# A change to a kernel

A Trainium2 kernel in Tile for eight cores. Each change is traced through the code before it is run; then its result is given, and at the end why.

## The inputs

From the reference program:

~~~python
kernel_name = 'mk_conv_preact_d2_conv_nhwc768_r4_8c146f'
_drawn_inputs = setup_float32
def setup_float32(seed: int=0):
    np.random.seed(seed)
    _w = jnp.asarray
    def _rec_inputs():
        import jax
        import jax.numpy as jnp
        _gk = jax.random.key(0)
        x = -0.0001538 + 1 * jax.random.normal(jax.random.fold_in(_gk, 1), (8, 32, 32, 192), jnp.float32)
        return x
    x = _rec_inputs()
    def _L0_conv_setup():
        import jax, jax.numpy as jnp
        import numpy as np
        DIM = 192
        NUM_HEADS = 12
        key = jax.random.key(0)
        k1, k2, k3 = jax.random.split(key, 3)
        x = jax.random.normal(k1, (8, 32, 32, DIM), dtype=jnp.float32)
        lim_qkv = float(np.sqrt(6.0 / (DIM + 3 * DIM)))
        lim_o = float(np.sqrt(6.0 / (DIM + DIM)))
        w_qkv = jax.random.uniform(k2, (DIM, 3 * DIM), jnp.float32, -lim_qkv, lim_qkv)
        w_o = jax.random.uniform(k3, (DIM, DIM), jnp.float32, -lim_o, lim_o)
        return {'x': x, 'w_qkv': w_qkv, 'w_o': w_o}
    _L0_conv_all = _L0_conv_setup()
    _L0_conv_in = {k: v for k, v in _L0_conv_all.items() if k in ('w_qkv', 'w_o')}
    del _L0_conv_all
    def _L1_conv_setup():
        import jax, jax.numpy as jnp
        import numpy as np
        DIM = 192
        NUM_BLOCKS = 4
        BLOCK = DIM // NUM_BLOCKS
        SCALE = 0.02
        def _block_mul(t, w):
            return jnp.einsum('...bd,bdk->...bk', t, w)
        key = jax.random.key(0)
        ks = jax.random.split(key, 7)
        x = jax.random.normal(ks[0], (8, 16, 16, DIM), dtype=jnp.float32)
        w1 = SCALE * jax.random.normal(ks[1], (2, NUM_BLOCKS, BLOCK, BLOCK), dtype=jnp.float32)
        b1 = SCALE * jax.random.normal(ks[2], (2, NUM_BLOCKS, BLOCK), dtype=jnp.float32)
        w2 = SCALE * jax.random.normal(ks[3], (2, NUM_BLOCKS, BLOCK, BLOCK), dtype=jnp.float32)
        b2 = SCALE * jax.random.normal(ks[4], (2, NUM_BLOCKS, BLOCK), dtype=jnp.float32)
        lim = 1.0 / np.sqrt(DIM)
        bias_w = jax.random.uniform(ks[5], (DIM, DIM), minval=-lim, maxval=lim, dtype=jnp.float32)
        bias_b = jax.random.uniform(ks[6], (DIM,), minval=-lim, maxval=lim, dtype=jnp.float32)
        return {'x': x, 'w1': w1, 'b1': b1, 'w2': w2, 'b2': b2, 'bias_w': bias_w, 'bias_b': bias_b}
    _L1_conv_all = _L1_conv_setup()
    _L1_conv_in = {k: v for k, v in _L1_conv_all.items() if k in ('w1', 'b1', 'w2', 'b2', 'bias_w', 'bias_b')}
    del _L1_conv_all
    return {'x': x, 'L0_conv_w_qkv': _L0_conv_in['w_qkv'], 'L0_conv_w_o': _L0_conv_in['w_o'], 'L1_conv_w1': _L1_conv_in['w1'], 'L1_conv_b1': _L1_conv_in['b1'], 'L1_conv_w2': _L1_conv_in['w2'], 'L1_conv_b2': _L1_conv_in['b2'], 'L1_conv_bias_w': _L1_conv_in['bias_w'], 'L1_conv_bias_b': _L1_conv_in['bias_b']}
def setup_float32(seed=0):
    import zlib
    import numpy as np
    out = dict(_drawn_inputs(seed))
    spreads = {}
    factors = {'L1_conv_w1': 3.392, 'L1_conv_b1': 8.0, 'L1_conv_w2': 2.739}
    for name, (base, spread) in spreads.items():
        noise = np.random.default_rng([zlib.crc32(name.encode()), seed]).standard_normal(out[name].shape)
        drawn = base * np.exp(spread * noise) if base else spread * noise
        out[name] = jnp.asarray(drawn.astype(out[name].dtype))
    for name, factor in factors.items():
        out[name] = (out[name] * factor).astype(out[name].dtype)
    return out
def setup_inputs():
    return {k: jnp.asarray(v).astype(jnp.bfloat16) for k, v in setup_float32(0).items()}
~~~

## The kernel

This version passes the check below.

~~~python
from collections import deque
import contextlib
import ml_dtypes
import numpy as np
import concourse.bass as bass
import concourse.tile as tile
from concourse import mybir
from concourse.libnrt import PhysicalAddress, get_dma_mask_from_physical, logical_to_physical_core_id
BF = mybir.dt.bfloat16
F32 = mybir.dt.float32
U32 = mybir.dt.uint32
ACT = mybir.ActivationFunctionType
ALU = mybir.AluOpType
RG = [list(range(8))]
PIECES = [(0, 0, 0, 64), (0, 0, 64, 128), (0, 1, 0, 128), (1, 0, 0, 128), (1, 1, 0, 64), (1, 1, 64, 128)]
SAFE = 240.0
def input_shard_spec():
    return {"x": (("core_a", "core_b", "hbm"), None, None, None)}
def _consts():
    p = np.arange(128)[:, None]
    a = np.arange(4)[None, :]
    tok = p * 4 + a
    h, w = tok // 32, tok % 32
    ke = np.arange(272)
    kh = np.concatenate([2 * (ke // 17), 2 * (ke // 17) + 1])
    kw = np.concatenate([ke % 17, ke % 17])
    th = 2 * np.pi * ((h[:, :, None] * kh + w[:, :, None] * kw) % 32) / 32.0
    fwd = np.concatenate([np.cos(th), -np.sin(th)], axis=2) / 32.0
    c = np.where((kw == 0) | (kw == 16), 1.0, 2.0) / 32.0
    thi = th.transpose(2, 1, 0).reshape(544, 512)
    ire = c[:, None] * np.cos(thi)
    iim = -c[:, None] * np.sin(thi)
    inv = np.zeros((128, 10, 512))
    for par in range(2):
        o = 272 * par
        for j in range(2):
            inv[:, 4 * par + j] = ire[o + j * 128:o + (j + 1) * 128]
            inv[:, 4 * par + 2 + j] = iim[o + j * 128:o + (j + 1) * 128]
        inv[64 * par:64 * par + 16, 8 + par] = ire[o + 256:o + 272]
        inv[64 * par + 32:64 * par + 48, 8 + par] = iim[o + 256:o + 272]
    bf = ml_dtypes.bfloat16
    g = np.kron(np.eye(16), np.ones((6, 6)) / 6144.0).astype(np.float32)
    blk = np.zeros((128, 6), np.float32)
    blk[:, 0:4] = np.kron(np.eye(4), np.ones((32, 1)))
    blk[0, 4] = blk[32, 4] = blk[64, 5] = blk[96, 5] = 1 / 6144.0
    return fwd.astype(bf), inv.astype(bf), g, blk
def kernel(tc, ins, outs):
    nc = tc.nc
    x = ins["x"]
    out = outs[0]
    fwd_np, inv_np, g_np, blk_np = _consts()
    fwd_d = nc.inline_tensor(fwd_np, name="c_fwd")
    inv_d = nc.inline_tensor(inv_np, name="c_inv")
    g_d = nc.inline_tensor(g_np, name="c_g")
    blk_d = nc.inline_tensor(blk_np, name="c_blk")
    V, S, P, T = nc.vector, nc.scalar, nc.gpsimd, nc.tensor
    W, NCH = 256, 4
    with contextlib.ExitStack() as es:
        es.enter_context(tc.manual_schedule(engines={mybir.EngineType.PE, mybir.EngineType.SP}))
        cst = es.enter_context(tc.sbuf_pool(name="cst", bufs=1))
        ppool = es.enter_context(tc.sbuf_pool(name="pp", bufs=8))
        wk = es.enter_context(tc.sbuf_pool(name="wk", bufs=2))
        dq = es.enter_context(tc.tile_pool(name="dq", bufs=1, space=bass.MemoryType.DRAM))
        xs = cst.tile([128, 2, 2, 2, 192], BF, name="xs")
        xv = x[:, :, :, :].flatten().rearrange("(s p a c) -> p s a c", s=2, p=128, a=4)
        for h, eng in ((0, nc.sync), (1, nc.scalar)):
            eng.dma_start(out=xs[:, h].rearrange("p s a c -> p s (a c)"), in_=xv[:, :, 2 * h:2 * h + 2].rearrange("p s a c -> p s (a c)"))
        def of_u(t, u):
            return t[:, u // 4, u % 2, (u // 2) % 2, :]
        warm = cst.tile([128, 512], BF, name="warm")
        V.memset(warm[:].bitcast(U32), 0)
        ident = cst.tile([128, 128], BF, name="ident")
        P.memset(ident[:], 1.0)
        P.affine_select(ident[:], ident[:], pattern=[[-1, 128]], compare_op=ALU.is_equal, fill=0.0, base=0, channel_multiplier=1)
        wqkv = cst.tile([96, 2, 576], BF, name="wqkv")
        nc.scalar.dma_start(out=wqkv[:], in_=ins["L0_conv_w_qkv"][:, :].rearrange("(a p) n -> p a n", p=96))
        blk = cst.tile([128, 6], F32, name="blk")
        nc.sync.dma_start(out=blk[:], in_=blk_d[:, :])
        gm = cst.tile([96, 96], F32, name="gm")
        nc.sync.dma_start(out=gm[:], in_=g_d[:, :])
        wo = cst.tile([96, 2, 192], BF, name="wo")
        nc.sync.dma_start(out=wo[:], in_=ins["L0_conv_w_o"][:, :].rearrange("(a p) n -> p a n", p=96))
        bw = cst.tile([96, 2, 192], BF, name="bw")
        nc.sync.dma_start(out=bw[:], in_=ins["L1_conv_bias_w"][:, :].rearrange("(a p) n -> p a n", p=96))
        w1bd = cst.tile([96, 2, 3, 96], BF, name="w1bd")
        w2bd = cst.tile([96, 2, 2, 96], BF, name="w2bd")
        wqp = cst.tile([96, 2, 12, 32], BF, name="wqp")
        wkp = cst.tile([96, 2, 12, 32], BF, name="wkp")
        V.memset(wkp[:].bitcast(U32), 0)
        V.memset(wqp[:].bitcast(U32), 0)
        ones = cst.tile([128, 32], BF, name="ones")
        V.memset(ones[:], 1.0)
        P.memset(w1bd[:].bitcast(U32), 0)
        P.memset(w2bd[:].bitcast(U32), 0)
        for hf in range(2):
            for b in range(2):
                sl = slice(48 * b, 48 * b + 48)
                nc.sync.dma_start(out=w1bd[sl, hf, 0:2, sl], in_=ins["L1_conv_w1"][:, 2 * hf + b, :, :].rearrange("r d k -> d r k"))
                nc.sync.dma_start(out=w2bd[sl, hf, :, sl], in_=ins["L1_conv_w2"][:, 2 * hf + b, :, :].rearrange("r d k -> d r k"))
        b1 = cst.tile([96, 2, 2], BF, name="b1")
        b2c = cst.tile([96, 2, 2], BF, name="b2c")
        for hf in range(2):
            nc.sync.dma_start(out=b1[:, :, hf:hf + 1], in_=ins["L1_conv_b1"][:, 2 * hf:2 * hf + 2, :].rearrange("r b k -> (b k) r").unsqueeze(2))
            nc.sync.dma_start(out=b2c[:, :, hf:hf + 1], in_=ins["L1_conv_b2"][:, 2 * hf:2 * hf + 2, :].rearrange("r b k -> (b k) r").unsqueeze(2))
        brow = cst.tile([97, 2, 2, 96], BF, name="brow")
        nc.sync.dma_start(out=brow[96:97, :, :, :], in_=ins["L1_conv_b2"][:, :, :].rearrange("r (h b) k -> h r (b k)", h=2).unsqueeze(0))
        bbrow = cst.tile([97, 192], BF, name="bbrow")
        nc.sync.dma_start(out=bbrow[96:97, :], in_=ins["L1_conv_bias_b"][:].unsqueeze(0))
        fwd = cst.tile([128, 4, 1088], BF, name="fwd")
        inv = cst.tile([128, 10, 512], BF, name="inv")
        for t in range(0, 4, 2):
            nc.sync.dma_start(out=fwd[:, t:t + 2, :], in_=fwd_d[:, t:t + 2, :])
        nc.sync.dma_start(out=inv[:], in_=inv_d[:, :, :])
        pid = nc.sync.partition_id()
        for hf in range(2):
            P.tensor_copy(wkp[:, hf, :, 0:16], wqkv[:, hf, 192:384].rearrange("p (h d) -> p h d", h=12))
        for hf in range(2):
            P.tensor_copy(wqp[:, hf, :, 0:16], wqkv[:, hf, 0:192].rearrange("p (h d) -> p h d", h=12))
        vaug = cst.tile([128, 8, 12, 17], BF, name="vaug")
        V.memset(vaug[:, :, :, 16:17], 1.0)
        mhalf = cst.tile([96, 2], F32, name="mhalf")
        P.memset(mhalf[:], -0.5)
        xT = cst.tile([96, 2, 1024], BF, name="xT")
        xn = cst.tile([96, 2, 1024], BF, name="xn")
        qT = cst.tile([128, 3, 1024], BF, name="qT")
        kT = cst.tile([128, 3, 1024], BF, name="kT")
        ats = [cst.tile([128, 2, 192], BF, name=f"at{c}") for c in range(NCH)]
        x1 = cst.tile([128, 8, 192], BF, name="x1")
        x1T = cst.tile([97, 2, 1024], BF, name="x1T")
        r1 = cst.tile([97, 2, 560], BF, name="r1")
        i1 = cst.tile([96, 2, 560], BF, name="i1")
        sums = cst.tile([96, 2, 2, NCH], F32, name="sums")
        def rstd_from(mean, ex2, name):
            var = wk.tile([96, 2], F32, name=f"var{name}", bufs=1)
            for hf in range(2):
                V.scalar_tensor_tensor(var[:, hf:hf + 1], mean[:, hf:hf + 1], mean[:, hf:hf + 1], ex2[:, hf:hf + 1], ALU.mult, ALU.subtract, reverse1=True)
            V.tensor_scalar(var[:], var[:], 0.0, 1e-5, ALU.max, ALU.add)
            rs = wk.tile([96, 2], F32, name=f"rs{name}", bufs=1)
            anchor["pow"] = P.tensor_tensor(rs[:], var[:], mhalf[:], ALU.pow)
            return rs
        anchor = {}
        def later(ins, name):
            tc.add_manual_dep(ins.ins, anchor[name].ins.name, mybir.DependencyInfo(mybir.DependencyClass.NoSync, mybir.DependencyReason.SCHED_ONLY))
        def qk_proj(dst, wp, g, c0, c1, ps, eng):
            n = c1 - c0
            for hf in range(2):
                T.matmul(ps[:, 0:n], wp[:, hf, 4 * g:4 * g + 4, :].rearrange("p h d -> p (h d)"), xn[:, hf, c0:c1], start=hf == 0, stop=hf == 1)
            if eng == 0:
                V.tensor_copy(dst[:, g, c0:c1], ps[:, 0:n])
            else:
                S.copy(dst[:, g, c0:c1], ps[:, 0:n])
        with tc.psum_pool(name="ps0", bufs=1) as ps0:
            tcols = (0, 256, 512, 1024)
            xTp = [ps0.tile([96, 2, tcols[i + 1] - tcols[i]], BF, name=f"xTp{i}") for i in range(3)]
            xsq = wk.tile([128, 2, 2, 2, 192], BF, name="xsq", bufs=1)
            for h in range(2):
                V.tensor_tensor(xsq[:, h], xs[:, h], xs[:, h], ALU.mult)
            sp = ps0.tile([128, 192], F32, name="sp")
            def col_sums(k, h):
                for a in range(2):
                    for s in range(2):
                        q = 2 * k + s
                        T.matmul(sp[32 * q:32 * q + 32, :], ones[:], (xs, xsq)[k][:, h, s, a, :], start=(h, a) == (0, 0), stop=(h, a) == (1, 1), tile_position=(0, 32 * q), skip_group_check=True)
            def tr(u):
                i = min(u // 2, 2)
                o = u * 128 - tcols[i]
                for hf in range(2):
                    T.transpose(xTp[i][:, hf, o:o + 128], of_u(xs, u)[:, hf * 96:(hf + 1) * 96], ident[:])
            col_sums(0, 0)
            tr(0)
            col_sums(0, 1)
            col_sums(1, 0)
            col_sums(1, 1)
            red = wk.tile([128, 32], F32, name="red", bufs=1)
            V.tensor_reduce(red[:], sp[:].rearrange("p (g c) -> p g c", c=6), mybir.AxisListType.X, ALU.add)
            redx = wk.tile([128, 32, 6], F32, name="redx", bufs=1)
            V.tensor_copy(redx[:], red[:].unsqueeze(2).broadcast_to([128, 32, 6]))
            tr(1)
            S.copy(xT[:, :, 0:256], xTp[0][:])
            tr(2)
            tr(3)
            S.copy(xT[:, :, 256:512], xTp[1][:])
            gp = ps0.tile([96, 2, 2], F32, name="gp")
            for hf in range(2):
                T.matmul(gp[:, hf, :], redx[:, 16 * hf:16 * hf + 16, :].rearrange("p g c -> p (g c)"), blk[:, 4:6], start=True, stop=True)
            for u in range(4, 8):
                tr(u)
            for hf in range(2):
                S.copy(xT[:, hf, 512:1024], xTp[2][:, hf, :])
            gs1 = wk.tile([96, 2, 2], F32, name="gs1", bufs=1)
            V.tensor_copy(gs1[:], gp[:])
            rs1 = rstd_from(gs1[:, :, 0], gs1[:, :, 1], "1")
            def normalize(c0, c1):
                return [V.tensor_scalar(xn[:, hf, c0:c1], xT[:, hf, c0:c1], gs1[:, hf, 0:1], rs1[:, hf:hf + 1], ALU.subtract, ALU.mult) for hf in range(2)]
            normalize(0, 256)
            kq = [ps0.tile([128, 256], F32, name=f"kq{i}") for i in range(2)]
            for hf in range(2):
                for i, w in enumerate((wkp, wqp)):
                    T.matmul(kq[i][:], w[:, hf, 0:4, :].rearrange("p h d -> p (h d)"), xn[:, hf, 0:256], start=hf == 0, stop=hf == 1)
            anchor["k"] = V.tensor_copy(kT[:, 0, 0:256], kq[0][:])
            S.copy(qT[:, 0, 0:256], kq[1][:])
            for c0, c1 in ((256, 512), (512, 1024)):
                for ins in normalize(c0, c1):
                    later(ins, "k")
        rcv, ys = {}, []
        setup = [P.memset(x1T[96:97, :, :].bitcast(U32), 0x3F803F80), P.memset(r1[0:96, :, 544:560], 0.0),
                 P.memset(r1[96:97, :, :].bitcast(U32), 0x3F803F80), P.memset(i1[:, :, 544:560], 0.0)]
        for h in range(2):
            ys.append(cst.tile([128, 2, 2, 192], BF, name=f"y{h}"))
            for s in range(2):
                rcv[h, s] = cst.tile([128, 7, 2, 192], BF, name=f"rcv{h}{s}")
                setup.append(P.memset(rcv[h, s][:].bitcast(U32), 0))
        for ins in setup:
            later(ins, "pow")
        part = cst.tile([96, 2, 4, 272], F32, name="part")
        pbf = cst.tile([96, 2, 4, 272], BF, name="pbf")
        xf = cst.tile([96, 2, 4, 272], BF, name="xf")
        w2cr = cst.tile([97, 2, 192], BF, name="w2cr")
        w2ci = cst.tile([96, 2, 192], BF, name="w2ci")
        bwT = cst.tile([96, 2, 192], BF, name="bwT")
        b1f = cst.tile([96, 2, 2], F32, name="b1f")
        psA = es.enter_context(tc.psum_pool(name="psA", bufs=1, reuse_waits="tile"))
        psM = es.enter_context(tc.psum_pool(name="psM", bufs=1, reuse_waits="tile"))
        def mbank(k):
            pool, tag = ((psM, "m"), (psA, "av"))[k]
            return pool.tile([128, 512], F32, name="mb", tag=tag)
        def v_proj(tp, k):
            ps = mbank(k)[:, 0:384].rearrange("p (t n) -> p t n", t=2)
            for i in range(2):
                t = 2 * tp + i
                for hf in range(2):
                    T.matmul(ps[:, i, :], xn[:, hf, t * 128:(t + 1) * 128], wqkv[:, hf, 384:576], start=hf == 0, stop=hf == 1)
            V.tensor_copy(vaug[:, 2 * tp:2 * tp + 2, :, 0:16], ps.rearrange("p t (h d) -> p t h d", h=12))
        def setup_w2(hf):
            def run():
                tp = psM.tile([96, 2, 96], BF, name="w2t", tag="m")
                for r in range(2):
                    T.transpose(tp[:, r, :], w2bd[:, hf, r, :], ident[0:96, 0:96])
                w2t = wk.tile([96, 2, 96], BF, name="w2ts", bufs=2)
                V.tensor_copy(w2t[:], tp[:])
                setup_state[hf] = w2t
            def run2():
                w2t = setup_state[hf]
                pp = psM.tile([97, 3, 96], F32, name="w2p", tag="m")
                T.matmul(pp[0:96, 0, :], w2t[:, 0, :], w2bd[:, hf, 1, :], start=True, stop=True)
                T.matmul(pp[0:96, 1, :], w2t[:, 1, :], w2bd[:, hf, 1, :], start=True, stop=True)
                T.matmul(pp[96:97, 2, :], b2c[:, 0, hf:hf + 1], w2bd[:, hf, 1, :], start=True, stop=True)
                later(V.tensor_copy(w2cr[0:96, hf, 0:96], w2bd[:, hf, 0, :]), "k")
                V.tensor_copy(w2cr[0:96, hf, 96:192], pp[0:96, 0, :])
                later(V.tensor_scalar(w2ci[:, hf, 0:96], w2bd[:, hf, 1, :], -1.0, None, ALU.mult), "k")
                V.tensor_tensor(w2ci[:, hf, 96:192], w2bd[:, hf, 0, :], pp[0:96, 1, :], ALU.subtract)
                later(V.tensor_copy(w2cr[96:97, hf, 0:96], brow[96:97, hf, 0, :]), "k")
                V.tensor_tensor(w2cr[96:97, hf, 96:192], pp[96:97, 2, :], brow[96:97, hf, 1, :], ALU.add)
            return [run, run2]
        setup_state = {}
        def setup_misc():
            later(V.tensor_scalar(w1bd[:, :, 2, :], w1bd[:, :, 1, :], -1.0, None, ALU.mult), "k")
            later(V.tensor_copy(b1f[:], b1[:]), "k")
            bp = psM.tile([96, 2, 192], BF, name="bwt", tag="m")
            for ci in range(2):
                for oi in range(2):
                    T.transpose(bp[:, ci, oi * 96:(oi + 1) * 96], bw[:, oi, ci * 96:(ci + 1) * 96], ident[0:96, 0:96])
            V.tensor_copy(bwT[:], bp[:])
        order = [(c, g) for g in range(3) for c in (0, 1)] + [(c, g) for c in (2, 3) for g in range(3)]
        qkmax = cst.tile([128, 2, 3, 4], F32, name="qkmax")
        guard = {}
        def guard_abs(i, t, g, h, after):
            ins = V.tensor_reduce(qkmax[:, i, g, h:h + 1], t[:, g, h * 256:(h + 1) * 256], mybir.AxisListType.X, ALU.max, apply_absolute_value=True)
            tc.add_manual_dep(ins.ins, after.ins.name, mybir.DependencyInfo(mybir.DependencyClass.NoSync, mybir.DependencyReason.SCHED_ONLY))
        def guard_flag():
            qk = wk.tile([128, 2, 3], F32, name="qk", bufs=1)
            V.tensor_reduce(qk[:], qkmax[:], mybir.AxisListType.X, ALU.max)
            bnd = wk.tile([128, 3], F32, name="bnd", bufs=1)
            V.tensor_tensor(bnd[:], qk[:, 0, :], qk[:, 1, :], ALU.mult)
            bp = mbank(0)
            for g in range(3):
                T.matmul(bp[0:1, 4 * g:4 * g + 4], bnd[:, g:g + 1], blk[:, 0:4], start=True, stop=True)
            top = wk.tile([1, 1], F32, name="top", bufs=1)
            V.tensor_reduce(top[:], bp[0:1, 0:12], mybir.AxisListType.X, ALU.max)
            flag = wk.tile([1, 1], U32, name="flag", bufs=1)
            V.tensor_scalar(flag[:], top[:], SAFE, None, ALU.is_le)
            guard["safe"] = nc.values_load(flag[0:1, 0:1], min_val=0, max_val=1, skip_runtime_bounds_check_because="a comparison gives 0 or 1")
        banks = [(c, g, kp, j) for c, g in order for kp in range(4) for j in range(4)]
        tiles = [banks[i:i + 3] for i in range(0, len(banks), 3)]
        NT = len(tiles)
        ptiles = {}
        avp = {}
        fills = deque()
        credit = [0]
        def fill(cost, fn):
            fills.append((cost, fn))
        def run_fill():
            if fills and credit[0] >= fills[0][0]:
                cost, fn = fills.popleft()
                credit[0] -= cost
                fn()
        def post_norm(c, g, av):
            rc = wk.tile([128, 2, 4, 1], F32, name="rc")
            V.reciprocal(rc[:], av[:, :, :, 16:17])
            o = ats[c][:, :, 64 * g:64 * g + 64].rearrange("p q (j d) -> p q j d", j=4)
            V.tensor_tensor(o, av[:, :, :, 0:16], rc[:].broadcast_to([128, 2, 4, 16]), ALU.mult)
        def post_tr(c, at):
            atp = psM.tile([96, 2, W], BF, name="atp", tag="m")
            for hf in range(2):
                for q in range(2):
                    T.transpose(atp[:, hf, q * 128:(q + 1) * 128], at[:, q, hf * 96:(hf + 1) * 96], ident[:])
            aT = wk.tile([96, 2, W], BF, name="aT")
            V.tensor_copy(aT[:], atp[:])
            return aT
        def post_x1(c, aT, q, k=0):
            xp = mbank(k)[:, 0:192]
            for hf in range(2):
                T.matmul(xp, aT[:, hf, q * 128:(q + 1) * 128], wo[:, hf, :], start=hf == 0, stop=hf == 1)
            V.tensor_tensor(x1[:, 2 * c + q, :], xp, of_u(xs, 2 * c + q), ALU.add)
        def post_xeo(c):
            xeo = wk.tile([128, 2, 192], BF, name="xeo")
            V.tensor_tensor(xeo[:, 0, :], x1[:, 2 * c, :], x1[:, 2 * c + 1, :], ALU.add)
            V.tensor_tensor(xeo[:, 1, :], x1[:, 2 * c, :], x1[:, 2 * c + 1, :], ALU.subtract)
            return xeo
        def post_x1T(c, aT, oh, k=0):
            xtp = mbank(k)[0:96, 0:W]
            for hf in range(2):
                T.matmul(xtp, wo[:, hf, oh * 96:(oh + 1) * 96], aT[:, hf, :], start=hf == 0, stop=hf == 1)
            cs = slice(c * W, (c + 1) * W)
            V.scalar_tensor_tensor(x1T[0:96, oh, cs], xtp, 0.0, xT[:, oh, cs], ALU.add, ALU.add, accum_out=sums[:, oh, 0, c:c + 1])
            sq = wk.tile([96, W], BF, name="sqs")
            if c == NCH - 1:
                S.activation(sq[:], x1T[0:96, oh, cs], ACT.Square, accum_out=sums[:, oh, 1, c:c + 1])
            else:
                V.scalar_tensor_tensor(sq[:], x1T[0:96, oh, cs], 0.0, x1T[0:96, oh, cs], ALU.add, ALU.mult, accum_out=sums[:, oh, 1, c:c + 1])
        def post_dft(cs, xeos, hf, f):
            dp = psM.tile([96, 272], F32, name="dp", tag="m")
            for n, (c, xeo) in enumerate(zip(cs, xeos)):
                T.matmul(dp[:], xeo[:, f % 2, hf * 96:(hf + 1) * 96], fwd[:, c, f * 272:(f + 1) * 272], start=n == 0, stop=n == len(cs) - 1)
            if cs[0] == 0:
                V.tensor_copy(part[:, hf, f, :], dp[:])
            else:
                V.tensor_tensor(pbf[:, hf, f, :], dp[:], part[:, hf, f, :], ALU.add)
        xeos = {}
        def queue_post(c, at):
            st = xeos[c] = {}
            fill(430, lambda: st.update(aT=post_tr(c, at)))
            fill(320, lambda: post_x1(c, st["aT"], 0))
            fill(320, lambda: (post_x1(c, st["aT"], 1), st.update(xeo=post_xeo(c))))
            fill(430, lambda: post_x1T(c, st["aT"], 0))
            fill(430, lambda: post_x1T(c, st["aT"], 1))
            if c == 0:
                return
            cs = (0, 1) if c == 1 else (c,)
            for hf in range(2):
                for f in range(4):
                    fill(230 * len(cs), lambda hf=hf, f=f: post_dft(cs, [xeos[k]["xeo"] for k in cs], hf, f))
        psS = es.enter_context(tc.psum_pool(name="psS", bufs=1, reuse_waits="tile"))
        big = psS.tile([128, 6, 512], F32, name="big")
        if True:
            def emit_scores(i):
                ps = big[:, 3 * (i % 2):3 * (i % 2) + 3, :]
                for k in range(2):
                    for b, (c, g, kp, j) in enumerate(tiles[i]):
                        r = slice(32 * j, 32 * j + 16)
                        kt = 2 * kp + k
                        T.matmul(ps[:, b, k * W:(k + 1) * W], kT[r, g, kt * 128:(kt + 1) * 128], qT[r, g, c * W:(c + 1) * W], start=True, stop=True, tile_position=(32 * j, 0))
                pt = ppool.tile([128, 3, 2, W], BF, name="pt", tag="pt")
                S.activation(pt[:].rearrange("p a k w -> p (a k w)"), ps.rearrange("p a w -> p (a w)"), ACT.Exp, scale=0.25)
                ptiles[i] = pt
            def emit_av(unit):
                i, b, (c, g, kp, j) = unit
                if (kp, j) == (0, 0):
                    avp[c, g] = mbank(1)[:, 0:136].rearrange("p (q h d) -> p q h d", q=2, h=4)
                for k in range(2):
                    for q in range(2):
                        last["mm"] = T.matmul(avp[c, g][:, q, j, :], ptiles[i][:, b, k, q * 128:(q + 1) * 128], vaug[:, 2 * kp + k, 4 * g + j, :],
                                 start=(kp, j, k, q) == (0, 0, 0, 0), stop=(kp, j, k, q) == (3, 3, 1, 1), skip_group_check=True)
                if (kp, j) == (3, 3) and (c, g) != order[-1]:
                    post_norm(c, g, avp[c, g])
                    if g == 2 and c < NCH - 1:
                        queue_post(c, ats[c])
                    return False
                return True
            def safe_attention():
                q_d = dq.tile([12, 8, 16, 128], BF, name="q_d")
                k_d = dq.tile([12, 16, 1024], BF, name="k_d")
                v_d = dq.tile([12, 8, 128, 17], BF, name="v_d")
                a_d = dq.tile([12, 8, 128, 16], BF, name="a_d")
                for h in range(12):
                    r = slice(32 * (h % 4), 32 * (h % 4) + 16)
                    nc.sync.dma_start(out=q_d[h].rearrange("u d t -> d u t"), in_=qT[r, h // 4, :].rearrange("d (u t) -> d u t", u=8))
                    nc.sync.dma_start(out=k_d[h], in_=kT[r, h // 4, :])
                    nc.sync.dma_start(out=v_d[h].rearrange("u t d -> t u d"), in_=vaug[:, :, h, :])
                kh = wk.tile([16, 1024], BF, name="kh", bufs=1)
                vh = wk.tile([128, 8, 17], BF, name="vh", bufs=1)
                qh = wk.tile([16, 128], BF, name="qh", bufs=1)
                with tc.For_i(0, 12) as h:
                    nc.sync.dma_start(out=kh[:], in_=k_d[bass.ds(h, 1)].rearrange("o d t -> (o d) t"))
                    nc.sync.dma_start(out=vh[:], in_=v_d[bass.ds(h, 1)].rearrange("o u t d -> t (o u) d"))
                    with tc.For_i(0, 8) as u:
                        nc.sync.dma_start(out=qh[:], in_=q_d[bass.ds(h, 1), bass.ds(u, 1)].rearrange("o z d t -> (o z d) t"))
                        ps = big[:, 0:2, :]
                        for k in range(2):
                            T.matmul(ps[:, k, :], qh[:], kh[:, k * 512:(k + 1) * 512], start=True, stop=True)
                        nmx = wk.tile([128, 1], F32, name="nmx")
                        V.tensor_reduce(nmx[:], ps[:, 0:2, :].rearrange("p a w -> p (a w)"), mybir.AxisListType.X, ALU.max)
                        V.tensor_scalar(nmx[:], nmx[:], -0.25, None, ALU.mult)
                        pe = wk.tile([128, 1024], BF, name="pe", bufs=1)
                        S.activation(pe[:], ps[:, 0:2, :].rearrange("p a w -> p (a w)"), ACT.Exp, scale=0.25, bias=nmx[:])
                        tp = big[:, 3, :].bitcast(BF)
                        for kt in range(8):
                            T.transpose(tp[:, kt * 128:(kt + 1) * 128], pe[:, kt * 128:(kt + 1) * 128], ident[:])
                        pT = wk.tile([128, 1024], BF, name="pT", bufs=1)
                        V.tensor_copy(pT[:], tp)
                        av = mbank(0)
                        for kt in range(8):
                            T.matmul(av[:, 0:17], pT[:, kt * 128:(kt + 1) * 128], vh[:, kt, :], start=kt == 0, stop=kt == 7)
                        ri = wk.tile([128, 1], F32, name="ri")
                        V.reciprocal(ri[:], av[:, 16:17])
                        oh = wk.tile([128, 16], BF, name="oh")
                        V.tensor_scalar(oh[:], av[:, 0:16], ri[:], None, ALU.mult)
                        nc.sync.dma_start(out=a_d[bass.ds(h, 1), bass.ds(u, 1)].rearrange("o z t d -> (o z t) d"), in_=oh[:])
                for c in range(NCH):
                    for q in range(2):
                        nc.sync.dma_start(out=ats[c][:, q, :].rearrange("t (h d) -> t h d", h=12), in_=a_d[:, 2 * c + q, :, :].rearrange("h t d -> t h d"))
                for c in range(NCH - 1):
                    queue_post(c, ats[c])
                while fills:
                    fills.popleft()[1]()
                c, g = order[-1]
                V.tensor_copy(avp[c, g][:, :, :, 0:16], ats[c][:, :, 64 * g:64 * g + 64].rearrange("p q (j d) -> p q j d", j=4))
                V.memset(avp[c, g][:, :, :, 16:17], 1.0)
            early = {
                0: [lambda: qk_proj(kT, wkp, 0, 256, 512, mbank(0), 0), lambda: v_proj(0, 1)],
                1: [lambda: qk_proj(kT, wkp, 0, 512, 768, mbank(0), 0), lambda: v_proj(1, 1)],
                2: [lambda: qk_proj(kT, wkp, 0, 768, 1024, mbank(0), 0), lambda: v_proj(2, 1)],
                3: [lambda: qk_proj(qT, wqp, 0, 256, 512, mbank(0), 0), lambda: v_proj(3, 1)],
            }
            def queue_proj(d, w, g, c0, c1):
                for o in range(c0, c1, 256):
                    fill(430, lambda o=o: qk_proj(d, w, g, o, o + 256, mbank(0), 0))
            for g in (1, 2):
                queue_proj(qT, wqp, g, 0, 512)
                queue_proj(kT, wkp, g, 0, 1024)
            for g in range(3):
                queue_proj(qT, wqp, g, 512, 1024)
            fill(430, setup_misc)
            last = {}
            riders = deque((i, t, g, h) for i, t in enumerate((qT, kT)) for g in range(3) for h in range(4))
            for hf in range(2):
                for fn in setup_w2(hf):
                    fill(250, fn)
            avq = deque()
            for i in range(NT):
                emit_scores(i)
                avq.extend((i, b, u) for b, u in enumerate(tiles[i]))
                for fn in early.get(i, []):
                    fn()
                if i >= 4:
                    credit[0] = min(credit[0] + 470, 1000)
                    n = 0
                    while avq and avq[0][0] <= i - 2 and n < 4:
                        n += 1
                        if not emit_av(avq.popleft()):
                            break
                    run_fill()
                    if i >= 23 and riders:
                        guard_abs(*riders.popleft(), last["mm"])
                        if not riders:
                            fills.appendleft((100, guard_flag))
            while fills:
                fills.popleft()[1]()
            while avq:
                emit_av(avq.popleft())
            with tc.If(guard["safe"] == 0, name="guard"):
                safe_attention()
            post_norm(*order[-1], avp[order[-1]])
        n_bank = [0]
        def tbank():
            n_bank[0] += 1
            return big[:, (n_bank[0] - 1) % 6, :]
        c = NCH - 1
        dps = {}
        pieces = [(hf, f) for f in (0, 2, 1, 3) for hf in range(2)]
        for (hf, f) in pieces[:6]:
            dps[hf, f] = tbank()
            T.matmul(dps[hf, f][0:96, 0:272], ident[0:96, 0:96], pbf[:, hf, f, :], start=True, stop=False)
        aT = post_tr(c, ats[c])
        for q in range(2):
            post_x1(c, aT, q, 1 - q)
        xeo = post_xeo(c)
        for oh in range(2):
            post_x1T(c, aT, oh, 1 - oh)
        w1s = cst.tile([96, 2, 3, 96], BF, name="w1s")
        bwTs = cst.tile([97, 2, 192], BF, name="bwTs")
        n_ev = [0]
        def dft_last(hf, f):
            T.matmul(dps[hf, f][0:96, 0:272], xeo[:, f % 2, hf * 96:(hf + 1) * 96], fwd[:, c, f * 272:(f + 1) * 272], start=False, stop=True)
            lo = 1 if f == 0 else 0
            (S.copy if n_ev[0] % 2 else V.tensor_copy)(xf[:, hf, f, lo:], dps[hf, f][0:96, lo:272])
            if f == 0:
                V.tensor_copy(dc[:, hf, :], dps[hf, f][0:96, 0:1])
            n_ev[0] += 1
        dc = wk.tile([96, 2, 1], F32, name="dc", bufs=1)
        for (hf, f) in pieces[:6]:
            dft_last(hf, f)
        for (hf, f) in pieces[6:]:
            dps[hf, f] = tbank()
            T.matmul(dps[hf, f][0:96, 0:272], ident[0:96, 0:96], pbf[:, hf, f, :], start=True, stop=False)
            dft_last(hf, f)
        gp2 = mbank(1)[0:96, 0:16]
        T.matmul(gp2, gm[:], sums[:].rearrange("p a b c -> p (a b c)"), start=True, stop=True)
        gs2 = wk.tile([96, 2, 2], F32, name="gs2", bufs=1)
        V.tensor_reduce(gs2[:].rearrange("p a b -> p (a b)"), gp2.rearrange("p (ab c) -> p ab c", c=NCH), mybir.AxisListType.X, ALU.add)
        rs2 = rstd_from(gs2[:, :, 0], gs2[:, :, 1], "2")
        for hf in range(2):
            V.tensor_scalar(w1s[:, hf, :, :], w1bd[:, hf, :, :], rs2[:, hf:hf + 1], None, ALU.mult)
        V.scalar_tensor_tensor(xf[:, :, 0, 0:1], gs2[:, :, 0:1], -32.0, dc[:], ALU.mult, ALU.add)
        mneg = wk.tile([96, 2], BF, name="mneg", bufs=1)
        V.tensor_scalar(mneg[:], gs2[:, :, 0:1].rearrange("p a b -> p (a b)"), -1.0, None, ALU.mult)
        for hf in range(2):
            V.tensor_scalar(bwTs[0:96, hf, :], bwT[:, hf, :], rs2[:, hf:hf + 1], None, ALU.mult)
        def mlp1(par, hf):
            fs = slice(272 * par, 272 * par + 272)
            rp = tbank()[0:96, 0:272]
            T.matmul(rp, w1s[:, hf, 0, :], xf[:, hf, par, :], start=True, stop=False)
            T.matmul(rp, w1s[:, hf, 2, :], xf[:, hf, 2 + par, :], start=False, stop=True)
            S.activation(r1[0:96, hf, fs], rp, ACT.Relu, bias=b1f[:, 0, hf:hf + 1])
            ip = tbank()[0:96, 0:272]
            T.matmul(ip, w1s[:, hf, 1, :], xf[:, hf, par, :], start=True, stop=False)
            T.matmul(ip, w1s[:, hf, 0, :], xf[:, hf, 2 + par, :], start=False, stop=True)
            V.tensor_scalar(i1[:, hf, fs], ip, b1f[:, 1, hf:hf + 1], 0.0, ALU.add, ALU.max)
        Y = cst.tile([128, 9, 192], BF, name="Y")
        def mlp2(par, j):
            fs = slice(272 * par + j * 128, 272 * par + (j + 1) * 128)
            yp = tbank()[:, 0:384].rearrange("p (h n) -> p h n", h=2)
            for hf in range(2):
                T.matmul(yp[:, hf, :], r1[:, hf, fs], w2cr[:, hf, :], start=True, stop=False)
                T.matmul(yp[:, hf, :], i1[:, hf, fs], w2ci[:, hf, :], start=False, stop=True)
            ypv = yp.rearrange("p h (r c) -> p h r c", r=2)
            S.copy(Y[:, 4 * par + j, :].rearrange("p (h c) -> p h c", h=2), ypv[:, :, 0, :])
            V.tensor_copy(Y[:, 4 * par + 2 + j, :].rearrange("p (h c) -> p h c", h=2), ypv[:, :, 1, :])
        def mlp2_rest():
            yp = tbank()[:, 0:192].rearrange("p (h c) -> p h c", h=2)
            for par in range(2):
                fs = slice(272 * par + 256, 272 * par + 288)
                for ri in range(2):
                    q = 64 * par + 32 * ri
                    for hf in range(2):
                        T.matmul(yp[q:q + 32, hf, :], r1[:, hf, fs], w2cr[:, hf, 96 * ri:96 * ri + 96], start=True, stop=False, tile_position=(0, q))
                        T.matmul(yp[q:q + 32, hf, :], i1[:, hf, fs], w2ci[:, hf, 96 * ri:96 * ri + 96], start=False, stop=True, tile_position=(0, q))
            S.copy(Y[:, 8, :].rearrange("p (h c) -> p h c", h=2), yp)
        bx = cst.tile([128, 4, 2, 192], F32, name="bx")
        def bias_tile(a):
            bp = tbank()[:, 0:384].rearrange("p (s n) -> p s n", s=2)
            for s in range(2):
                ts = slice((2 * a + s) * 128, (2 * a + s + 1) * 128)
                T.matmul(bp[:, s, :], x1T[0:96, 0, ts], bwTs[0:96, 0, :], start=True, stop=False)
                T.matmul(bp[:, s, :], x1T[0:97, 1, ts], bwTs[0:97, 1, :], start=False, stop=True)
            V.tensor_tensor(bx[:, a, :, :], bp, x1[:, 2 * a:2 * a + 2, :], ALU.add)
        mlp1(0, 0)
        mlp1(0, 1)
        rowp = mbank(0)
        for hf in range(2):
            T.matmul(rowp[96:97, 0:192], mneg[:, hf:hf + 1], bwTs[0:96, hf, :], start=hf == 0, stop=hf == 1)
        V.tensor_tensor(bwTs[96:97, 1, :], rowp[96:97, 0:192], bbrow[96:97, :], ALU.add)
        mlp1(1, 0)
        mlp1(1, 1)
        mlp2(0, 0)
        mlp2(0, 1)
        bias_tile(0)
        mlp2(1, 0)
        mlp2(1, 1)
        mlp2_rest()
        def inv_tile(a):
            ts = slice(a * 128, (a + 1) * 128)
            ep, op = tbank()[:, 0:192], tbank()[:, 0:192]
            for par, ps in ((0, ep), (1, op)):
                for j in range(4):
                    T.matmul(ps, inv[:, 4 * par + j, ts], Y[:, 4 * par + j, :], start=j == 0, stop=False)
                T.matmul(ps, inv[:, 8 + par, ts], Y[:, 8, :], start=False, stop=True)
            esb = wk.tile([128, 192], F32, name="esb")
            S.copy(esb[:], ep)
            sd = wk.tile([128, 2, 192], F32, name="sd")
            V.tensor_tensor(sd[:, 0, :], op, esb[:], ALU.add)
            V.tensor_tensor(sd[:, 1, :], esb[:], op, ALU.subtract)
            V.tensor_tensor(ys[a // 2][:, :, a % 2, :], sd[:], bx[:, a, :, :], ALU.add)
        for a in range(4):
            inv_tile(a)
            if a < 3:
                bias_tile(a + 1)
        ov = out[:, :, :, :].flatten().rearrange("(r s p a c) -> p r s a c", r=8, s=2, p=128, a=4)
        with tc.collective(replica_groups=RG, shared_outs=[r[:] for r in rcv.values()], sems=len(PIECES)) as cc:
            for arm in tc.SwitchCoreId([mybir.EngineType.Pool]):
                rank = arm.logical % 8
                base = arm.logical - rank
                p0 = logical_to_physical_core_id(base, arm.node_id_4)
                if rank:
                    pa = PhysicalAddress.from_phys(p0, node_id=arm.node_id_4)
                    mask = get_dma_mask_from_physical(int(arm) % 128, p0)
                    for i, (h, s, q0, q1) in enumerate(PIECES):
                        cc.remote_dma(rcv[h, s][q0:q1, rank - 1].rearrange("p a c -> p (a c)"), ys[h][q0:q1, s].rearrange("p a c -> p (a c)"),
                                      remote_sem=cc.sems[i], pid=pa.pnc, routing_id=pa.rid, dma_engine_mask=mask)
                else:
                    cc.wait_entry_barrier(synchronizes=[r[:] for r in rcv.values()])
                    tot = sum(bin(get_dma_mask_from_physical(logical_to_physical_core_id(base + r, arm.node_id_4), p0)).count("1") for r in range(1, 8))
                    for i, (h, s, q0, q1) in enumerate(PIECES):
                        cc.wait_inc(cc.sems[i], tot, acquire=[rcv[h, s][q0:q1]])
            for h in range(2):
                for s in range(2):
                    nc.sync.dma_start(out=ov[:, 0, s, 2 * h:2 * h + 2, :], in_=ys[h][:, s], cond=pid == 0)
                for (ph, s, q0, q1) in PIECES:
                    if ph == h:
                        nc.sync.dma_start(out=ov[q0:q1, 1:8, s, 2 * h:2 * h + 2, :], in_=rcv[h, s][q0:q1], cond=pid == 0)
~~~

## The check

Each version is built for the chip and then run in the instruction-level simulator with its race detector on. The run must end, and the outputs must be finite and agree with the reference within bounds. A version can fail by a data race, a semaphore race, a deadlock, NaN or inf, wrong values, a read of memory that it has not written, or a refusal by the build. The simulator fills memory that was never written with NaN and refuses most reads of bytes that still belong to an earlier tile. Tile gives a tile its slot at its first write; tiles of one tag take their slots in the order in which the code first writes them, while other ready work may be reordered; a deadlock over slots is found when the kernel is built.

## Change 1, to the kernel above

~~~diff
--- before.py
+++ after.py
@@ -324,10 +324,7 @@
             cs = slice(c * W, (c + 1) * W)
             V.scalar_tensor_tensor(x1T[0:96, oh, cs], xtp, 0.0, xT[:, oh, cs], ALU.add, ALU.add, accum_out=sums[:, oh, 0, c:c + 1])
             sq = wk.tile([96, W], BF, name="sqs")
-            if c == NCH - 1:
-                S.activation(sq[:], x1T[0:96, oh, cs], ACT.Square, accum_out=sums[:, oh, 1, c:c + 1])
-            else:
-                V.scalar_tensor_tensor(sq[:], x1T[0:96, oh, cs], 0.0, x1T[0:96, oh, cs], ALU.add, ALU.mult, accum_out=sums[:, oh, 1, c:c + 1])
+            V.scalar_tensor_tensor(sq[:], x1T[0:96, oh, cs], 0.0, x1T[0:96, oh, cs], ALU.add, ALU.mult, accum_out=sums[:, oh, 1, c:c + 1])
         def post_dft(cs, xeos, hf, f):
             dp = psM.tile([96, 272], F32, name="dp", tag="m")
             for n, (c, xeo) in enumerate(zip(cs, xeos)):
@@ -350,18 +347,18 @@
             for hf in range(2):
                 for f in range(4):
                     fill(230 * len(cs), lambda hf=hf, f=f: post_dft(cs, [xeos[k]["xeo"] for k in cs], hf, f))
-        psS = es.enter_context(tc.psum_pool(name="psS", bufs=1, reuse_waits="tile"))
-        big = psS.tile([128, 6, 512], F32, name="big")
+        ps_scores = contextlib.ExitStack()
+        psS = ps_scores.enter_context(tc.psum_pool(name="psS", bufs=2, reuse_waits="tile"))
         if True:
             def emit_scores(i):
-                ps = big[:, 3 * (i % 2):3 * (i % 2) + 3, :]
+                ps = psS.tile([128, 3, 512], F32, name="sps", tag="s")
                 for k in range(2):
                     for b, (c, g, kp, j) in enumerate(tiles[i]):
                         r = slice(32 * j, 32 * j + 16)
                         kt = 2 * kp + k
                         T.matmul(ps[:, b, k * W:(k + 1) * W], kT[r, g, kt * 128:(kt + 1) * 128], qT[r, g, c * W:(c + 1) * W], start=True, stop=True, tile_position=(32 * j, 0))
                 pt = ppool.tile([128, 3, 2, W], BF, name="pt", tag="pt")
-                S.activation(pt[:].rearrange("p a k w -> p (a k w)"), ps.rearrange("p a w -> p (a w)"), ACT.Exp, scale=0.25)
+                S.activation(pt[:].rearrange("p a k w -> p (a k w)"), ps[:].rearrange("p a w -> p (a w)"), ACT.Exp, scale=0.25)
                 ptiles[i] = pt
             def emit_av(unit):
                 i, b, (c, g, kp, j) = unit
@@ -395,15 +392,19 @@
                     nc.sync.dma_start(out=vh[:], in_=v_d[bass.ds(h, 1)].rearrange("o u t d -> t (o u) d"))
                     with tc.For_i(0, 8) as u:
                         nc.sync.dma_start(out=qh[:], in_=q_d[bass.ds(h, 1), bass.ds(u, 1)].rearrange("o z d t -> (o z d) t"))
-                        ps = big[:, 0:2, :]
+                        ps = xtb
                         for k in range(2):
-                            T.matmul(ps[:, k, :], qh[:], kh[:, k * 512:(k + 1) * 512], start=True, stop=True)
+                            T.matmul(ps[k][:], qh[:], kh[:, k * 512:(k + 1) * 512], start=True, stop=True)
                         nmx = wk.tile([128, 1], F32, name="nmx")
-                        V.tensor_reduce(nmx[:], ps[:, 0:2, :].rearrange("p a w -> p (a w)"), mybir.AxisListType.X, ALU.max)
+                        mx = wk.tile([128, 2], F32, name="mx")
+                        for k in range(2):
+                            V.tensor_reduce(mx[:, k:k + 1], ps[k][:], mybir.AxisListType.X, ALU.max)
+                        V.tensor_reduce(nmx[:], mx[:], mybir.AxisListType.X, ALU.max)
                         V.tensor_scalar(nmx[:], nmx[:], -0.25, None, ALU.mult)
                         pe = wk.tile([128, 1024], BF, name="pe", bufs=1)
-                        S.activation(pe[:], ps[:, 0:2, :].rearrange("p a w -> p (a w)"), ACT.Exp, scale=0.25, bias=nmx[:])
-                        tp = big[:, 3, :].bitcast(BF)
+                        for k in range(2):
+                            S.activation(pe[:, k * 512:(k + 1) * 512], ps[k][:], ACT.Exp, scale=0.25, bias=nmx[:])
+                        tp = mbank(0)[:].bitcast(BF)
                         for kt in range(8):
                             T.transpose(tp[:, kt * 128:(kt + 1) * 128], pe[:, kt * 128:(kt + 1) * 128], ident[:])
                         pT = wk.tile([128, 1024], BF, name="pT", bufs=1)
@@ -426,6 +427,8 @@
                 c, g = order[-1]
                 V.tensor_copy(avp[c, g][:, :, :, 0:16], ats[c][:, :, 64 * g:64 * g + 64].rearrange("p q (j d) -> p q j d", j=4))
                 V.memset(avp[c, g][:, :, :, 16:17], 1.0)
+                for k in dps:
+                    preload(k)
             early = {
                 0: [lambda: qk_proj(kT, wkp, 0, 256, 512, mbank(0), 0), lambda: v_proj(0, 1)],
                 1: [lambda: qk_proj(kT, wkp, 0, 512, 768, mbank(0), 0), lambda: v_proj(1, 1)],
@@ -464,47 +467,67 @@
                         guard_abs(*riders.popleft(), last["mm"])
                         if not riders:
                             fills.appendleft((100, guard_flag))
+            ps_scores.close()
+            psT = es.enter_context(tc.psum_pool(name="psT", bufs=6, reuse_waits="tile"))
+            def tbank():
+                return psT.tile([128, 512], F32, name="tb", tag="t")
+            pieces = [(hf, f) for f in (0, 2, 1, 3) for hf in range(2)]
+            dps = {}
+            def preload(k):
+                hf, f = pieces[k]
+                T.matmul(dps[k][0:96, 0:272], ident[0:96, 0:96], pbf[:, hf, f, :], start=True, stop=False)
             while fills:
                 fills.popleft()[1]()
+            while avq[0][0] < NT - 1:
+                emit_av(avq.popleft())
+            for k in range(3):
+                dps[k] = tbank()
+                preload(k)
             while avq:
                 emit_av(avq.popleft())
+            c = NCH - 1
+            xtb = [tbank()]
+            x1p = tbank()[:, 0:384].rearrange("p (q n) -> p q n", q=2)
+            xtb.append(tbank())
+            xtp = [t[0:96, 0:W] for t in xtb]
+            for q in range(2):
+                T.matmul(x1p[:, q, :], ident[:], of_u(xs, 2 * c + q), start=q == 0, stop=False, skip_group_check=True)
             with tc.If(guard["safe"] == 0, name="guard"):
                 safe_attention()
             post_norm(*order[-1], avp[order[-1]])
-        n_bank = [0]
-        def tbank():
-            n_bank[0] += 1
-            return big[:, (n_bank[0] - 1) % 6, :]
-        c = NCH - 1
-        dps = {}
-        pieces = [(hf, f) for f in (0, 2, 1, 3) for hf in range(2)]
-        for (hf, f) in pieces[:6]:
-            dps[hf, f] = tbank()
-            T.matmul(dps[hf, f][0:96, 0:272], ident[0:96, 0:96], pbf[:, hf, f, :], start=True, stop=False)
         aT = post_tr(c, ats[c])
+        dps[3] = mbank(1)
+        preload(3)
         for q in range(2):
-            post_x1(c, aT, q, 1 - q)
+            for hf in range(2):
+                T.matmul(x1p[:, q, :], aT[:, hf, q * 128:(q + 1) * 128], wo[:, hf, :], start=False, stop=(q, hf) == (1, 1), skip_group_check=True)
+        for oh in range(2):
+            for hf in range(2):
+                T.matmul(xtp[oh], wo[:, hf, oh * 96:(oh + 1) * 96], aT[:, hf, :], start=hf == 0, stop=hf == 1)
+        S.copy(x1[:, 2 * c:2 * c + 2, :], x1p)
         xeo = post_xeo(c)
+        cs = slice(c * W, (c + 1) * W)
         for oh in range(2):
-            post_x1T(c, aT, oh, 1 - oh)
+            V.scalar_tensor_tensor(x1T[0:96, oh, cs], xtp[oh], 0.0, xT[:, oh, cs], ALU.add, ALU.add, accum_out=sums[:, oh, 0, c:c + 1])
+            sq = wk.tile([96, W], BF, name="sqs")
+            S.activation(sq[:], x1T[0:96, oh, cs], ACT.Square, accum_out=sums[:, oh, 1, c:c + 1])
         w1s = cst.tile([96, 2, 3, 96], BF, name="w1s")
         bwTs = cst.tile([97, 2, 192], BF, name="bwTs")
-        n_ev = [0]
-        def dft_last(hf, f):
-            T.matmul(dps[hf, f][0:96, 0:272], xeo[:, f % 2, hf * 96:(hf + 1) * 96], fwd[:, c, f * 272:(f + 1) * 272], start=False, stop=True)
+        dc = wk.tile([96, 2, 1], F32, name="dc", bufs=1)
+        def dft_last(k):
+            hf, f = pieces[k]
+            T.matmul(dps[k][0:96, 0:272], xeo[:, f % 2, hf * 96:(hf + 1) * 96], fwd[:, c, f * 272:(f + 1) * 272], start=False, stop=True)
             lo = 1 if f == 0 else 0
-            (S.copy if n_ev[0] % 2 else V.tensor_copy)(xf[:, hf, f, lo:], dps[hf, f][0:96, lo:272])
+            (V.tensor_copy if k in (1, 4, 6) else S.copy)(xf[:, hf, f, lo:], dps[k][0:96, lo:272])
             if f == 0:
-                V.tensor_copy(dc[:, hf, :], dps[hf, f][0:96, 0:1])
-            n_ev[0] += 1
-        dc = wk.tile([96, 2, 1], F32, name="dc", bufs=1)
-        for (hf, f) in pieces[:6]:
-            dft_last(hf, f)
-        for (hf, f) in pieces[6:]:
-            dps[hf, f] = tbank()
-            T.matmul(dps[hf, f][0:96, 0:272], ident[0:96, 0:96], pbf[:, hf, f, :], start=True, stop=False)
-            dft_last(hf, f)
-        gp2 = mbank(1)[0:96, 0:16]
+                V.tensor_copy(dc[:, hf, :], dps[k][0:96, 0:1])
+        for k in range(4):
+            dft_last(k)
+        for k in range(4, 8):
+            dps[k] = tbank()
+            preload(k)
+            dft_last(k)
+        gp2 = mbank(0)[0:96, 0:16]
         T.matmul(gp2, gm[:], sums[:].rearrange("p a b c -> p (a b c)"), start=True, stop=True)
         gs2 = wk.tile([96, 2, 2], F32, name="gs2", bufs=1)
         V.tensor_reduce(gs2[:].rearrange("p a b -> p (a b)"), gp2.rearrange("p (ab c) -> p ab c", c=NCH), mybir.AxisListType.X, ALU.add)
@@ -551,9 +574,10 @@
             bp = tbank()[:, 0:384].rearrange("p (s n) -> p s n", s=2)
             for s in range(2):
                 ts = slice((2 * a + s) * 128, (2 * a + s + 1) * 128)
-                T.matmul(bp[:, s, :], x1T[0:96, 0, ts], bwTs[0:96, 0, :], start=True, stop=False)
+                T.matmul(bp[:, s, :], ident[:], x1[:, 2 * a + s, :], start=True, stop=False)
+                T.matmul(bp[:, s, :], x1T[0:96, 0, ts], bwTs[0:96, 0, :], start=False, stop=False)
                 T.matmul(bp[:, s, :], x1T[0:97, 1, ts], bwTs[0:97, 1, :], start=False, stop=True)
-            V.tensor_tensor(bx[:, a, :, :], bp, x1[:, 2 * a:2 * a + 2, :], ALU.add)
+            S.copy(bx[:, a, :, :], bp)
         mlp1(0, 0)
         mlp1(0, 1)
         rowp = mbank(0)
@@ -562,12 +586,13 @@
         V.tensor_tensor(bwTs[96:97, 1, :], rowp[96:97, 0:192], bbrow[96:97, :], ALU.add)
         mlp1(1, 0)
         mlp1(1, 1)
+        bias_tile(0)
         mlp2(0, 0)
         mlp2(0, 1)
-        bias_tile(0)
         mlp2(1, 0)
         mlp2(1, 1)
         mlp2_rest()
+        bias_tile(1)
         def inv_tile(a):
             ts = slice(a * 128, (a + 1) * 128)
             ep, op = tbank()[:, 0:192], tbank()[:, 0:192]
@@ -575,15 +600,13 @@
                 for j in range(4):
                     T.matmul(ps, inv[:, 4 * par + j, ts], Y[:, 4 * par + j, :], start=j == 0, stop=False)
                 T.matmul(ps, inv[:, 8 + par, ts], Y[:, 8, :], start=False, stop=True)
-            esb = wk.tile([128, 192], F32, name="esb")
-            S.copy(esb[:], ep)
-            sd = wk.tile([128, 2, 192], F32, name="sd")
-            V.tensor_tensor(sd[:, 0, :], op, esb[:], ALU.add)
-            V.tensor_tensor(sd[:, 1, :], esb[:], op, ALU.subtract)
-            V.tensor_tensor(ys[a // 2][:, :, a % 2, :], sd[:], bx[:, a, :, :], ALU.add)
+            t = wk.tile([128, 2, 192], F32, name="t")
+            V.tensor_tensor(t[:], ep.unsqueeze(1).broadcast_to([128, 2, 192]), bx[:, a, :, :], ALU.add)
+            V.tensor_tensor(ys[a // 2][:, 0, a % 2, :], t[:, 0, :], op, ALU.add)
+            V.tensor_tensor(ys[a // 2][:, 1, a % 2, :], t[:, 1, :], op, ALU.subtract)
         for a in range(4):
             inv_tile(a)
-            if a < 3:
+            if 0 < a < 3:
                 bias_tile(a + 1)
         ov = out[:, :, :, :].flatten().rearrange("(r s p a c) -> p r s a c", r=8, s=2, p=128, a=4)
         with tc.collective(replica_groups=RG, shared_outs=[r[:] for r in rcv.values()], sems=len(PIECES)) as cc:
~~~

### Trace

1. The hunks in order.
 - `post_x1T`: the ScalarE Square branch goes; it now serves only c = 0..2.
 - Score pool: `big` (6 banks) becomes tag "s", `bufs=2`, three banks per tile, in its own ExitStack.
 - `safe_attention`: scores go to `xtb[0]` and `xtb[1]`, with a new `mx`, two Exp calls, `tp` in `mbank(0)`, and repeated preloads.
 - Tail of attention: psS closes; psT opens (tag "t", 6 one-bank slots); preloads 0..2 come early; `x1p` and `xtb` are made before the guard.
 - Last chunk: `dps[3]` in "av", x1 accumulated in PSUM, pieces 4..7 in psT, `gp2` in `mbank(0)`.
 - `bias_tile`: x1 is added by an identity matmul and evacuated by ScalarE; its call places move.
 - `inv_tile`: `t` replaces `esb` and `sd`.

2. PSUM space. During attention: psA 1 bank, psM 1, psS 2 × 3 = 6, total 8. After `ps_scores.close()`: 1 + 1 + 6 = 8. psS is the last PSUM pool opened, so closing it is last-in first-out. No score tile is used after it: `emit_scores` runs only in the main loop. The budget fits exactly the 8 banks that the Trainium skill's PSUM page gives. In SBUF, `esb` and `sd` (4608 bytes with two buffers) give way to `t` (3072); `mx` is tiny.

3. Score loop. Banks are 12 × 16 = 192, so NT = 64 full tiles of 3. Trip 0 takes slot 0, trip 1 slot 1, trip 2 waits for Exp of tile 0, trip 63 for Exp of tile 61. Each Exp depends only on matmuls already issued on PE. The alternation is that of `3 * (i % 2)`; all three banks are written before the read. Closed.

4. Drain order. Are all post fills queued when `while fills:` runs before the last av units? (2,2) ends at unit 143, tile 47. From i = 4 up to 4 units leave per step while 3 arrive, and a 16-unit group takes 4 or 5 steps, so the backlog is gone long before i = 63. Its `queue_post(2, ...)` is in `fills` by then, and pbf is complete when `preload(0)` is traced. The riders run at i = 23..46, so `guard_flag` is queued too and sets `guard["safe"]`. At loop end tile 62 and 63 units remain, since `avq[0][0] <= i - 2` caps at 61; `while avq[0][0] < NT - 1` stops with three units of tile 63, never on an empty deque.

5. psT slots. First writes in code order: dps[0], dps[1], dps[2], x1p, then xtb[0] and xtb[1]. That is six live tiles in six slots. Pieces 4..7 need one freed: x1p after `S.copy(x1[...], x1p)`, xtb after the x1T reads, dps[0] after its evacuation. All of those readers wait on PE work issued before `preload(4)`: the x1p matmuls, the xtp matmuls and `dft_last(0..3)`. PE is in manual order, and no awaited release needs a later matmul. No deadlock.

6. Is "av" free for `dps[3] = mbank(1)`? The last avp is read by `post_norm(*order[-1], ...)`, traced before; post_tr ahead of it on PE needs those same ats values. The write of preload(3) follows both reads. `mbank(0)` goes atp, gp2, rowp, each with its reader before the next first write. Closed.

7. x1p accumulation. `start=q == 0`: q = 0 clears the written bits of the bank on all four quadrants and writes columns 0..191. q = 1 has start False on columns 192..383, whose bits are clear, so it overwrites. The wo matmuls then add to both halves with start False, and nothing restarts that bank in between. The Trainium skill's PSUM page allows groups on disjoint columns with only one `first_mm`. `of_u(xs, 6)` and `of_u(xs, 7)` are [128,192] bf16 loaded by DMA; ident is exact. The result is attention output plus x, as before. ScalarE reads PSUM and writes bf16 SBUF, which is legal.

8. The guard branch. xtb is first written inside `tc.If` and the loop, then written outside by the xtp matmuls. If the branch is skipped, are these banks still being read by an earlier Exp? The av matmuls of tiles 62 and 63 are ahead on PE and need pt62 and pt63, hence those Exps have finished. Outside, each xtp is written with `start=hf == 0`, and only [0:96, 0:256] is read, so nothing relies on the branch's data. How the builder treats a slot first given inside a branch is not shown by the printed lines; this stays a residual risk.

9. Would the branch run? q has spread near sqrt(192) × 0.051 = 0.7, maxima near 3; 16 products near 10 give about 160, below 240. Probably it does not. Its body still has to build: `ps[k][:]` is [128,512] per bank, `mx` columns are both written before the reduce, `pe` halves are both written, and `mbank(0)[:].bitcast(BF)` is [128,1024], one bank. After new pbf values `for k in dps: preload(k)` redoes 0..2 with start True; keys 3..7 are not yet in `dps`. The names `dps`, `preload` and `xtb` are bound before the call.

10. Last chunk. `dft_last(k)` uses kernel-level c = 3; functions that loop over c use their own. k = 0 and 1 are the f = 0 pieces for both hf: xf from column 1, dc from column 0; `xf[:, :, 0, 0:1]` is filled later from dc. ScalarE and VectorE touch dps[0] together only if unordered, and Tile serializes same-bank pairs of engines in one tensor. All eight pieces come before mlp1. Column c = 3 of `sums` is written by both accum outputs before gp2.

11. `bias_tile(0)` now runs before mlp2. It reads row 96 of bwTs, written after rowp and traced earlier, and the ones row of x1T. K = 128 identity with start True, then K = 96 and K = 97 with start False: one group per s; the second s clears bits only after the first has finished accumulating. bx holds bias plus x1, as before.

12. inv_tile call order: bias 0, bias 1, inv 0, inv 1, bias 2, inv 2, bias 3, inv 3. Each `bx[:, a]` is written before its read. t = ep + bx for both s; then t[0] + op and t[1] − op, the same sums. Each VectorE instruction has one PSUM input and one SBUF input, so the one-PSUM-input limit on the Trainium skill's PSUM page is kept. ep and op are separate slots whose VectorE readers free them.

13. Weighing. Space, slot order, written bits, operands and every new read close. The riskiest new access is the xtp write into banks whose first writer sits in the conditional; it closes on the av matmuls of tile 63, which order PE behind the final Exp, and on the start flags. No certain fault was found; a pass is forecast, with the tile first written in a branch as the main doubt.

Verdict before the run: it passes the check (chance of passing: 77 in 100).

### Result

The version passed the check.

## Why change 1 passed

A near version deadlocked:

~~~text
concourse.bass_interp.DeadlockException: Deadlock detected!
Tile tb_2102 (needed by I-2031, BassTileConditionalBlock from kernel.py::494) is waiting for a slot of tag 't' of pool 'psT' (bufs=6); only 4 of that tag's slots are held (by tb_2008, tb_2010, tb_2012, tb_2027), but this control-flow block can't start until as many are free as its body uses.
If the tiles on a line above must be live at the same time, raise bufs= for their tag or give some of them another tag.
Core 0, ins I-2300, InstReciprocal from kernel.py::299 deadlocked waiting for instruction I-2295, InstMemset from kernel.py::429 to complete in instruction I-2300
[cut]
~~~

From that version to this one:

~~~diff
--- before.py
+++ after.py
@@ -393,5 +393,5 @@
                     with tc.For_i(0, 8) as u:
                         nc.sync.dma_start(out=qh[:], in_=q_d[bass.ds(h, 1), bass.ds(u, 1)].rearrange("o z d t -> (o z d) t"))
-                        ps = [tbank() for _ in range(2)]
+                        ps = xtb
                         for k in range(2):
                             T.matmul(ps[k][:], qh[:], kh[:, k * 512:(k + 1) * 512], start=True, stop=True)
@@ -405,5 +405,5 @@
                         for k in range(2):
                             S.activation(pe[:, k * 512:(k + 1) * 512], ps[k][:], ACT.Exp, scale=0.25, bias=nmx[:])
-                        tp = tbank()[:].bitcast(BF)
+                        tp = mbank(0)[:].bitcast(BF)
                         for kt in range(8):
                             T.transpose(tp[:, kt * 128:(kt + 1) * 128], pe[:, kt * 128:(kt + 1) * 128], ident[:])
@@ -487,7 +487,8 @@
                 emit_av(avq.popleft())
             c = NCH - 1
-            xtp = [tbank()[0:96, 0:W]]
+            xtb = [tbank()]
             x1p = tbank()[:, 0:384].rearrange("p (q n) -> p q n", q=2)
-            xtp.append(tbank()[0:96, 0:W])
+            xtb.append(tbank())
+            xtp = [t[0:96, 0:W] for t in xtb]
             for q in range(2):
                 T.matmul(x1p[:, q, :], ident[:], of_u(xs, 2 * c + q), start=q == 0, stop=False, skip_group_check=True)
~~~

The place that could break is slot demand at `with tc.If(guard["safe"] == 0, name="guard")`. Tag "t" has six slots. At the guard, four tiles are already written: `dps[0]`, `dps[1]`, `dps[2]` and `x1p`. Their readers, `dft_last` and `S.copy(x1[:, 2 * c:2 * c + 2, :], x1p)`, come after the block, so none of the four frees before it.

The near version's body made three more tiles, `ps = [tbank() for _ in range(2)]` and `tp = tbank()`, against two free slots. The `xtp` tiles held none, being first written after the block. The message gives the rule: the block "can't start until as many are free as its body uses", with four held by `tb_2008`, `tb_2010`, `tb_2012` and `tb_2027`. `InstReciprocal`, likely that of `post_norm`, then waited for the branch's `InstMemset`.

Here `ps = xtb` uses the two tiles that the code after the guard needs anyway, and `tp = mbank(0)[:].bitcast(BF)` moves to tag "m". Four held plus two fill six. In "m", `V.tensor_copy(pT[:], tp)` reads `tp` before the next `av` is first written, so one slot serves both. The passing run shows no chip behaviour.

The trace in hindsight. The forecast was right. Step 5 decided it: it counted four early tiles plus `xtb[0]` and `xtb[1]` in six slots, and found that the later reuse frees. It never set that count against what the branch body needs before the block can start. Step 8 put this down as unseen builder behaviour; the result settles that the block builds with two slots free.

Step 4 is false in "a 16-unit group takes 4 or 5 steps": the group of units 48 to 63 takes six, trips 18 to 23, since three units become eligible per trip once caught up. Its conclusion stands. Step 9's magnitudes for q and k are an estimate.

To carry over. When a conditional block takes new tiles from a PSUM tag while a tile of that tag that its body does not use, such as `x1p`, is held across it, count the slots of that tag held when the block starts, and check that the new tiles its body takes, each counted, fit in the rest; this rule comes from the deadlock message.
